# A change to a kernel

A Trainium2 kernel in raw Bass. Each change is traced through the code before it is run; then its result is given, and at the end why.

## The reference

~~~python
import numpy as np
import jax
import jax.numpy as jnp
def _softmax(x, axis=-1):
    return jax.nn.softmax(x, axis=axis)
def _gelu(x):
    return jax.nn.gelu(x, approximate=True)
def _silu(x):
    return jax.nn.silu(x)
def _sigmoid(x):
    return jax.nn.sigmoid(x)
def _layernorm(x, axis=-1, eps=1e-05):
    m = jnp.mean(x, axis=axis, keepdims=True)
    v = jnp.var(x, axis=axis, keepdims=True)
    return (x - m) / jnp.sqrt(v + eps)
def _scatter_add(tgt, idx, src, axis=0):
    return tgt.at[idx].add(src)
def _segment_sum(src, seg, n):
    return jax.ops.segment_sum(src, seg, n)
kernel_name = 'mk_adaln_ffn_d1_seqx_r8_d6c93b'
def setup_inputs(seed: int=0):
    np.random.seed(seed)
    _w = jnp.asarray
    def _rec_inputs():
        import jax
        import jax.numpy as jnp
        _rk = jax.random.key(seed)
        x = -7.109e-05 + 0.9999 * jax.random.normal(jax.random.fold_in(_rk, 1), (8, 128, 128), jnp.float32)
        _lenS = 128 - jax.random.randint(jax.random.fold_in(_rk, 7), (8,), 0, max(1, 128 // 4) + 1, jnp.int32)
        _lenS2 = 128 - jax.random.randint(jax.random.fold_in(_rk, 8), (8,), 0, max(1, 128 // 4) + 1, jnp.int32)
        itok_B_0_8 = jax.random.randint(jax.random.fold_in(_rk, 11), (8,), 0, 9, jnp.int32)
        return (x, itok_B_0_8)
    x, itok_B_0_8 = _rec_inputs()
    def _L0_cond_setup():
        import jax, jax.numpy as jnp
        import numpy as np
        LN_EPS = 1e-05
        key = jax.random.key(seed)
        ks = jax.random.split(key, 8)
        B, S, H, A, L = (32, 256, 128, 32, 10)
        return {'hidden_states': jax.random.normal(ks[0], (B, S, H), dtype=jnp.float32), 'language_ids': jax.random.randint(ks[1], (B,), 0, L, dtype=jnp.int64), 'W1': jax.random.normal(ks[2], (L, H, A), dtype=jnp.float32) * (1.0 / np.sqrt(H)), 'b1': jnp.zeros((L, A), dtype=jnp.float32), 'W2': jax.random.normal(ks[3], (L, A, H), dtype=jnp.float32) * (1.0 / np.sqrt(A)), 'b2': jnp.zeros((L, H), dtype=jnp.float32), 'gamma': jnp.ones((L, H), dtype=jnp.float32), 'beta': jnp.zeros((L, H), dtype=jnp.float32)}
    _L0_cond_all = _L0_cond_setup()
    _L0_cond_in = {k: v for k, v in _L0_cond_all.items() if k in ('W1', 'b1', 'W2', 'b2', 'gamma', 'beta')}
    del _L0_cond_all
    def _L0_ffn_setup():
        import jax, jax.numpy as jnp
        import numpy as np
        S, B, D, FF, E = (128, 2, 128, 256, 8)
        key = jax.random.key(seed)
        ks = jax.random.split(key, 8)
        s = 0.02
        return {'hidden_states': jax.random.normal(ks[0], (S, B, D), dtype=jnp.float32), 'router_w': jax.random.normal(ks[1], (E, D), dtype=jnp.float32) * s, 'expert_gate': jax.random.normal(ks[2], (E, D, FF), dtype=jnp.float32) * s, 'expert_up': jax.random.normal(ks[3], (E, D, FF), dtype=jnp.float32) * s, 'expert_down': jax.random.normal(ks[4], (E, FF, D), dtype=jnp.float32) * s, 'shared_gate': jax.random.normal(ks[5], (D, FF), dtype=jnp.float32) * s, 'shared_up': jax.random.normal(ks[6], (D, FF), dtype=jnp.float32) * s, 'shared_down': jax.random.normal(ks[7], (FF, D), dtype=jnp.float32) * s}
    _L0_ffn_all = _L0_ffn_setup()
    _L0_ffn_in = {k: v for k, v in _L0_ffn_all.items() if k in ('router_w', 'expert_gate', 'expert_up', 'expert_down', 'shared_gate', 'shared_up', 'shared_down')}
    del _L0_ffn_all
    return {'x': x, 'itok_B_0_8': itok_B_0_8, 'L0_cond_W1': _L0_cond_in['W1'], 'L0_cond_b1': _L0_cond_in['b1'], 'L0_cond_W2': _L0_cond_in['W2'], 'L0_cond_b2': _L0_cond_in['b2'], 'L0_cond_gamma': _L0_cond_in['gamma'], 'L0_cond_beta': _L0_cond_in['beta'], 'L0_ffn_router_w': _L0_ffn_in['router_w'], 'L0_ffn_expert_gate': _L0_ffn_in['expert_gate'], 'L0_ffn_expert_up': _L0_ffn_in['expert_up'], 'L0_ffn_expert_down': _L0_ffn_in['expert_down'], 'L0_ffn_shared_gate': _L0_ffn_in['shared_gate'], 'L0_ffn_shared_up': _L0_ffn_in['shared_up'], 'L0_ffn_shared_down': _L0_ffn_in['shared_down']}
def reference(x, itok_B_0_8, L0_cond_W1, L0_cond_b1, L0_cond_W2, L0_cond_b2, L0_cond_gamma, L0_cond_beta, L0_ffn_router_w, L0_ffn_expert_gate, L0_ffn_expert_up, L0_ffn_expert_down, L0_ffn_shared_gate, L0_ffn_shared_up, L0_ffn_shared_down):
    import jax
    import jax.numpy as jnp
    def _L0_cond_ref(hidden_states, language_ids, W1, b1, W2, b2, gamma, beta):
        import jax, jax.numpy as jnp
        import numpy as np
        LN_EPS = 1e-05
        w1 = W1[language_ids]
        w2 = W2[language_ids]
        h = jnp.einsum('bsh,bha->bsa', hidden_states, w1) + b1[language_ids][:, None, :]
        h = jax.nn.relu(h)
        adapted = jnp.einsum('bsa,bah->bsh', h, w2) + b2[language_ids][:, None, :]
        x = hidden_states + adapted
        mean = jnp.mean(x, axis=-1, keepdims=True)
        var = jnp.mean(jnp.square(x - mean), axis=-1, keepdims=True)
        normed = (x - mean) * jax.lax.rsqrt(var + LN_EPS)
        return normed * gamma[language_ids][:, None, :] + beta[language_ids][:, None, :]
    def _L0_ffn_ref(hidden_states, router_w, expert_gate, expert_up, expert_down, shared_gate, shared_up, shared_down):
        import jax, jax.numpy as jnp
        import numpy as np
        S, B, D, FF, E = (128, 2, 128, 256, 8)
        seq, bs, d = hidden_states.shape
        n_experts = expert_gate.shape[0]
        x = hidden_states.reshape(-1, d)
        logits = jnp.einsum('td,ed->te', x, router_w)
        top_logit = jnp.max(logits, axis=-1)
        top_idx = jnp.argmax(logits, axis=-1)
        score = jax.nn.sigmoid(top_logit)
        onehot = jax.nn.one_hot(top_idx, n_experts, dtype=x.dtype)
        xs = x * score[:, None]
        g = jnp.einsum('td,edf->etf', xs, expert_gate)
        u = jnp.einsum('td,edf->etf', xs, expert_up)
        h = jax.nn.silu(g) * u
        eo = jnp.einsum('etf,efd->etd', h, expert_down)
        moe_out = jnp.einsum('te,etd->td', onehot, eo)
        sh = jax.nn.silu(x @ shared_gate) * (x @ shared_up) @ shared_down
        return (moe_out + sh).reshape(seq, bs, d)
    x = x + _L0_ffn_ref(_L0_cond_ref(x, itok_B_0_8, L0_cond_W1, L0_cond_b1, L0_cond_W2, L0_cond_b2, L0_cond_gamma, L0_cond_beta), L0_ffn_router_w, L0_ffn_expert_gate, L0_ffn_expert_up, L0_ffn_expert_down, L0_ffn_shared_gate, L0_ffn_shared_up, L0_ffn_shared_down)
    return x
_drawn_inputs = setup_inputs
def setup_inputs(seed=0):
    import zlib
    import numpy as np
    out = dict(_drawn_inputs(seed))
    spreads = {'L0_cond_b1': (0.0, 0.8),
     'L0_cond_b2': (0.0, 0.8),
     'L0_cond_gamma': (1.0, 0.6),
     'L0_cond_beta': (0.0, 0.8)}
    factors = {'L0_cond_W1': 8.0,
     'L0_cond_W2': 8.0,
     'L0_ffn_router_w': 8.0,
     'L0_ffn_expert_gate': 8.0,
     'L0_ffn_expert_up': 8.0,
     'L0_ffn_expert_down': 8.0,
     'L0_ffn_shared_gate': 6.311,
     'L0_ffn_shared_up': 6.285,
     'L0_ffn_shared_down': 6.283}
    for name, (base, spread) in spreads.items():
        noise = np.random.default_rng([zlib.crc32(name.encode()), seed]).standard_normal(out[name].shape)
        drawn = base * np.exp(spread * noise) if base else spread * noise
        out[name] = jnp.asarray(drawn.astype(out[name].dtype))
    for name, factor in factors.items():
        out[name] = (out[name] * factor).astype(out[name].dtype)
    return out
~~~

## The kernel

This version passes the check below. Lines that stand in the diff are not repeated here, as marked.

~~~python
from contextlib import ExitStack
import concourse.bass as bass
from concourse import mybir
from concourse.alu_op_type import AluOpType as ALU
P = 128
F32 = mybir.dt.float32
BF16 = mybir.dt.bfloat16
I32 = mybir.dt.int32
U32 = mybir.dt.uint32
ACT = mybir.ActivationFunctionType
AX_X = mybir.AxisListType.X
LN_EPS = 1e-5
def adaln_moe_kernel(nc, x, ids, w1, b1, w2, b2, gamma, beta, router_w,
                     expert_gate, expert_up, expert_down, shared_gate, shared_up, shared_down, out):
    B, S, H = x.shape
    L, _, A = w1.shape
    E, _, FF = expert_gate.shape
    K2 = FF // P
    T = B * S
    assert S == P and H == P and K2 == 2
    GROUPS = 2
    GB = B // GROUPS
    OVER = (T - P) // P
    TILES = E + OVER
    ROW = H + 1
    NO_TOKEN = 4 * T
    slots_x = nc.dram_tensor("slots_x", (TILES * P, ROW), F32, kind="Internal").ap()
    slots_r = nc.dram_tensor("slots_r", (TILES * P, H), F32, kind="Internal").ap()
    out_rows = out.rearrange("b s h -> (b s) h")
    with ExitStack() as ctx:
        def sb(name, shape, dt=F32):
            return ctx.enter_context(nc.sbuf_tensor(name, shape, dt))
        def sem(name):
            return ctx.enter_context(nc.semaphore(name))
        bank = [ctx.enter_context(nc.psum_tensor(f"bank{i}", [P, 512], F32)) for i in range(8)]
        ident = sb("ident", [P, P])
# ... lines 37 to 45 stand in the diff
        ids_sb = sb("ids_sb", [L, B], I32)
        w1_all = sb("w1_all", [P, L, A])
        w2_all = sb("w2_all", [A + 1, L, H])
        b1_rows = sb("b1_rows", [L, A])
        gamma_rows = sb("gamma_rows", [L, H])
        beta_rows = sb("beta_rows", [L, H])
        rw_rows = sb("rw_rows", [E, H])
        gu_sh = sb("gu_sh", [P, 2, FF])
        down_sh = sb("down_sh", [P, K2, H])
        gu_ex = sb("gu_ex", [P, E, 2 * FF])
        down_ex = sb("down_ex", [P, E, K2, H])
        lang_hot = sb("lang_hot", [L, B])
        params = sb("params", [P, 3 * B + E])
        w1_sel = sb("w1_sel", [P, B, A])
        xT = sb("xT", [P, B, S])
        hT = sb("hT", [A + 1, B, S])
        v = sb("v", [P, B, H])
# ... lines 63 to 68 stand in the diff
        top = sb("top", [P, B])
        score = sb("score", [P, B])
# ... lines 71 to 91 stand in the diff
        sg = sb("sg", [P, 2, 512])
        hs = sb("hs", [P, K2, T])
        r_rows = sb("r_rows", [P, B, H])
        slot_x = sb("slot_x", [P, TILES, ROW])
        slot_r = sb("slot_r", [P, TILES, H])
        exT = sb("exT", [P, 2, P])
        eg = sb("eg", [P, 2, FF])
# ... lines 99 to 105 stand in the diff
        lang_hot_done, params_ps, params_done = sem("lang_hot_done"), sem("params_ps"), sem("params_done")
        w1_sel_done, xT_ps, xT_done = sem("w1_sel_done"), sem("xT_ps"), sem("xT_done")
        hT_ps, hT_done, ad_ps, v_done = sem("hT_ps"), sem("hT_done"), sem("ad_ps"), sem("v_done")
        stats_done, mv_done, std_done, rstd_done = sem("stats_done"), sem("mv_done"), sem("std_done"), sem("rstd_done")
# ... lines 110 to 115 stand in the diff
        sg_ps, su_ps, sg_done, hs_done = sem("sg_ps"), sem("su_ps"), sem("sg_done"), sem("hs_done")
        sd_ps, r_done = sem("sd_ps"), sem("r_done")
        X_PIECES = [(0, 1), (1, 4), (4, 9), (9, TILES)]
        R_PIECES = [(0, 4), (4, TILES)]
        slot_x_in = [sem(f"slot_x_in{i}") for i in range(len(X_PIECES))]
        slot_r_in = [sem(f"slot_r_in{i}") for i in range(len(R_PIECES))]
        exT_ps, exT_done, gu_ps, eg_done = sem("exT_ps"), sem("exT_done"), sem("gu_ps"), sem("eg_done")
        eh_done, ehT_ps, ehT_done = sem("eh_done"), sem("ehT_ps"), sem("ehT_done")
        y_ps, y_done = sem("y_ps"), sem("y_done")
# ... lines 125 to 130 stand in the diff
            xr = x.rearrange("b s h -> s b h")
# ... lines 132 to 142 stand in the diff
                         empty_row[:].unsqueeze(1).to_broadcast([P, TILES, ROW])).then_inc(fill_x, 16)
            sp.dma_start(gu_sh[:, 0, :], shared_gate).then_inc(sh_in, 16)
            sp.dma_start(gu_sh[:, 1, :], shared_up).then_inc(sh_in, 16)
            sp.dma_start(down_sh[:], shared_down.rearrange("(k p) h -> p k h", p=P)).then_inc(sh_in, 16)
            sp.dma_start(slots_r.rearrange("(j p) h -> p j h", p=P),
                         empty_row[:, 0:H].unsqueeze(1).to_broadcast([P, TILES, H])).then_inc(fill_r, 16)
            sp.dma_start(gu_ex[:, :, 0:FF], expert_gate.rearrange("e d f -> d e f")).then_inc(gu_in, 16)
            sp.dma_start(gu_ex[:, :, FF:2 * FF], expert_up.rearrange("e d f -> d e f")).then_inc(gu_in, 16)
            sp.dma_start(down_ex[:], expert_down.rearrange("e (k p) h -> p e k h", p=P)).then_inc(down_in, 16)
            sp.wait_ge(x_out, 16 * B)
            for i, (a, b) in enumerate(X_PIECES):
                sp.dma_start(slot_x[:, a:b, :], slots_x[a * P:b * P, :].rearrange("(j p) w -> p j w", p=P)
                             ).then_inc(slot_x_in[i], 16)
            sp.wait_ge(r_out, 16 * B)
            for i, (a, b) in enumerate(R_PIECES):
                sp.dma_start(slot_r[:, a:b, :], slots_r[a * P:b * P, :].rearrange("(j p) h -> p j h", p=P)
                             ).then_inc(slot_r_in[i], 16)
        @block.gpsimd
        def _(pool):
            nc.gpsimd.memset(ident[:], 0.0).then_inc(pool_const, 1)
            pool.wait_ge(pool_const, 1)
            nc.gpsimd.affine_select(out=ident[:], in_=ident[:], compare_op=ALU.not_equal, fill=1.0, base=0,
# ... lines 165 to 190 stand in the diff
                pool.wait_ge(x_rows_done, b + 1)
                nc.gpsimd.indirect_dma_start(
                    out=slots_x, out_offset=bass.IndirectOffsetOnAxis(ap=slot[:, b:b + 1], axis=0),
                    in_=x_rows[:, b, :], in_offset=None).then_inc(x_out, 16)
            pool.wait_ge(fill_r, 16)
            for b in range(B):
                pool.wait_ge(r_done, b // GB + 1)
                nc.gpsimd.indirect_dma_start(
                    out=slots_r, out_offset=bass.IndirectOffsetOnAxis(ap=slot[:, b:b + 1], axis=0),
                    in_=r_rows[:, b, :], in_offset=None).then_inc(r_out, 16)
            for j in range(TILES):
                pool.wait_ge(slot_x_in[piece_of(X_PIECES, j)], 16)
                pool.wait_ge(y_done, j + 1)
                nc.gpsimd.indirect_dma_start(
                    out=out_rows,
                    out_offset=bass.IndirectOffsetOnAxis(ap=slot_x[:, j, H:H + 1].bitcast(U32), axis=0),
                    in_=y[:, j % 4, :], in_offset=None, bounds_check=T - 1, oob_is_err=False,
                ).then_inc(y_out[j % 4], 16)
            for i in range(4):
# ... lines 210 to 228 stand in the diff
                    pe.wait_ge(w1_sel_done, b + 1)
# ... lines 230 to 236 stand in the diff
                for b in range(g * GB, (g + 1) * GB):
                    pe.wait_ge(hT_done, b + 1)
# ... lines 239 to 310 stand in the diff
                pe.wait_ge(ehT_done, j + 1)
# ... lines 312 to 335 stand in the diff
                    turn_h(j - 1)
        @block.scalar
        def _(act):
# ... lines 339 to 345 stand in the diff
            act.wait_ge(params_done, 1)
            for g in range(GROUPS):
                act.wait_ge(hT_ps, g + 1)
# ... lines 349 to 424 stand in the diff
                                    ALU.is_equal).then_inc(route, 1)
            dve.wait_ge(route, 1)
            nc.vector.tensor_tensor(ranked[:], is_top[:], rev[:].unsqueeze(1).to_broadcast([P, B, E]),
                                    ALU.mult).then_inc(route, 1)
# ... lines 429 to 503 stand in the diff
                if 2 <= j < TILES + 2:
                    finish(j - 2)
                if j <= TILES:
                    h_evacuate(j - 1)
_INS = ["x", "itok_B_0_8", "L0_cond_W1", "L0_cond_b1", "L0_cond_W2", "L0_cond_b2", "L0_cond_gamma", "L0_cond_beta",
        "L0_ffn_router_w", "L0_ffn_expert_gate", "L0_ffn_expert_up", "L0_ffn_expert_down",
        "L0_ffn_shared_gate", "L0_ffn_shared_up", "L0_ffn_shared_down"]
def kernel(**inputs):
    import numpy as _np
    import concourse.bacc as _bacc
    from concourse import mybir as _mybir
    from concourse.bass_utils import run_bass_kernel_spmd as _run
    nc = _bacc.Bacc("TRN2", target_bir_lowering=False, num_devices=1)
    arrays, args = {}, []
    for name in _INS:
        a = _np.ascontiguousarray(inputs[name])
        arrays[f"in_{name}_dram"] = a
        args.append(nc.dram_tensor(f"in_{name}_dram", a.shape, _mybir.dt.from_np(a.dtype), kind="ExternalInput").ap())
    out = nc.dram_tensor("out_dram", inputs["x"].shape, _mybir.dt.float32, kind="ExternalOutput").ap()
    adaln_moe_kernel(nc, *args, out)
    r = _run(nc, [arrays], core_ids=[0])
    return r.results[0]["out_dram"]
~~~

## The check

Each version is built for the chip and then run in the instruction-level simulator with its race detector on. The run must end, and the outputs must be finite and agree with the reference within bounds. A version can fail by a data race, a semaphore race, a deadlock, NaN or inf, wrong values, a read of memory that it has not written, or a refusal by the build. The simulator fills memory that was never written with NaN and refuses most reads of bytes that still belong to an earlier tile.

## Change 1, to the kernel above

~~~diff
--- before.py
+++ after.py
@@ -37,9 +37,11 @@
         tri = sb("tri", [P, P], BF16)
         ones = sb("ones", [P, P], BF16)
         rev = sb("rev", [P, E])
-        before = sb("before", [P, E, E])
-        thresholds = sb("thresholds", [P, OVER])
-        tile_no = sb("tile_no", [P, OVER])
+        before = sb("before", [E, E], BF16)
+        behind = sb("behind", [1, E], BF16)
+        thresholds = sb("thresholds", [E, OVER])
+        bounds = sb("bounds", [1, OVER, E - 1])
+        warm = sb("warm", [P, 512], BF16)
         lang_no = sb("lang_no", [P, 1])
         empty_row = sb("empty_row", [P, ROW])
         x_tok = sb("x_tok", [P, B, H])
@@ -63,6 +65,7 @@
         stats = sb("stats", [P, B, 6])
         mv = sb("mv", [P, B, 2])
         std = sb("std", [P, B])
+        eps = sb("eps", [P, 1])
         rstd = sb("rstd", [P, B])
         z = sb("z", [P, B, H])
         nT = sb("nT", [P, B, S])
@@ -71,21 +74,18 @@
         is_top = sb("is_top", [P, B, E])
         ranked = sb("ranked", [P, B, E])
         first = sb("first", [P, B])
-        hot = sb("hot", [P, B + 1, E], BF16)
-        over_k = sb("over_k", [P, E, OVER])
-        over_n = sb("over_n", [P, E])
-        over_m = sb("over_m", [P, E, E])
-        over_at = sb("over_at", [P, E])
-        shift0 = sb("shift0", [P, E])
-        shift = sb("shift", [P, E])
-        pos1 = sb("pos1", [P, B, E])
-        pos2 = sb("pos2", [P, B, E])
-        pos3 = sb("pos3", [P, B, E])
-        rank = sb("rank", [P, B])
-        slot_f = sb("slot_f", [P, B])
+        hot = sb("hot", [P, B, E], BF16)
+        over_k = sb("over_k", [E, OVER])
+        over_n = sb("over_n", [E, 1], BF16)
+        base = sb("base", [P, B])
+        place_hot = sb("place_hot", [P, B, E])
+        place = sb("place", [P, B])
+        slot_fix = sb("slot_fix", [P, B])
+        shift_hot = sb("shift_hot", [P, B, E])
+        shift = sb("shift", [P, B])
+        shifted = sb("shifted", [P, B])
         slot = sb("slot", [P, B], U32)
-        over_end = sb("over_end", [1, E])
-        past = sb("past", [1, OVER, E])
+        past = sb("past", [1, OVER, E - 1])
         over_ex_f = sb("over_ex_f", [1, OVER])
         over_ex = sb("over_ex", [1, OVER], I32)
         x_rows = sb("x_rows", [P, B, ROW])
@@ -99,7 +99,7 @@
         eh = sb("eh", [P, 2, FF])
         ehT = sb("ehT", [P, 2, K2, P])
         y = sb("y", [P, 4, H])
-        x_in = [sem(f"x_in{i}") for i in range(4)]
+        x_in = [sem(f"x_in{i}") for i in range(3)]
         ids_in, w1_in, w2_in, par_in = sem("ids_in"), sem("w1_in"), sem("w2_in"), sem("par_in")
         sh_in, gu_in, down_in = sem("sh_in"), sem("gu_in"), sem("down_in")
         pool_const, dve_const = sem("pool_const"), sem("dve_const")
@@ -110,6 +110,7 @@
         z_done, zT_ps, nT_done = sem("z_done"), sem("zT_ps"), sem("nT_done")
         logits_ps, top_done, score_done = sem("logits_ps"), sem("top_done"), sem("score_done")
         route, hot_done, pos_ps, pos_read = sem("route"), sem("hot_done"), sem("pos_ps"), sem("pos_read")
+        count_ps, over_n_done, shift_ps, warm_set = sem("count_ps"), sem("over_n_done"), sem("shift_ps"), sem("warm_set")
         slot_done, over_ex_done = sem("slot_done"), sem("over_ex_done")
         n_ps, x_rows_done = sem("n_ps"), sem("x_rows_done")
         fill_x, fill_r, x_out, r_out = sem("fill_x"), sem("fill_r"), sem("x_out"), sem("r_out")
@@ -125,6 +126,11 @@
         y_out = [sem(f"y_out{i}") for i in range(4)]
         def piece_of(pieces, j):
             return next(i for i, (a, b) in enumerate(pieces) if a <= j < b)
+        EX_X, EX_GU, EX_H, EX_Y = (2, 5), (0, 1), (4, 7), (3, 6)
+        SH_BANKS = [(0, 1), (4, 7)]
+        def load_languages(engine):
+            row = ids.rearrange("(a b) -> a b", a=1)
+            return [engine.value_load(row[0:1, b:b + 1], min_val=0, max_val=L - 1) for b in range(B)]
         block = ctx.enter_context(nc.Block())
         @block.sync
         def _(sp):
@@ -132,11 +138,10 @@
             sp.dma_start(x_tok[:, 0:2, :], xr[:, 0:2, :]).then_inc(x_in[0], 16)
             sp.dma_start(ids_sb[:], ids.rearrange("(a b) -> a b", a=1).to_broadcast([L, B])).then_inc(ids_in, 16)
             sp.dma_start(w1_all[:], w1.rearrange("l h a -> h l a")).then_inc(w1_in, 16)
-            sp.dma_start(x_tok[:, 4:6, :], xr[:, 4:6, :]).then_inc(x_in[2], 16)
+            sp.dma_start(x_tok[:, 4:8, :], xr[:, 4:8, :]).then_inc(x_in[2], 16)
             sp.dma_start(w2_all[A:A + 1, :, :], b2.rearrange("(a l) h -> a l h", a=1)).then_inc(w2_in, 16)
             sp.dma_start(gamma_rows[:], gamma).then_inc(par_in, 16)
             sp.dma_start(beta_rows[:], beta).then_inc(par_in, 16)
-            sp.dma_start(b1_rows[:], b1).then_inc(par_in, 16)
             sp.dma_start(rw_rows[:], router_w).then_inc(par_in, 16)
             sp.wait_ge(dve_const, 2)
             sp.dma_start(slots_x.rearrange("(j p) w -> p j w", p=P),
@@ -165,26 +170,27 @@
                                     pattern=[[-1, P]], channel_multiplier=1).then_inc(pool_const, 1)
             nc.gpsimd.iota(lang_no[:], [[0, 1]], base=0, channel_multiplier=1,
                            allow_small_or_imprecise_dtypes=True).then_inc(pool_const, 1)
-            pool.wait_ge(ids_in, 16)
-            lang = [nc.gpsimd.value_load(ids_sb[0:1, b:b + 1], min_val=0, max_val=L - 1) for b in range(B)]
+            lang = load_languages(pool)
             pool.wait_ge(w1_in, 16)
             for b in range(B):
                 nc.gpsimd.tensor_copy(w1_sel[:, b:b + 1, :], w1_all[:, bass.ds(lang[b], 1), :]).then_inc(w1_sel_done, 1)
             nc.gpsimd.memset(tri[:], 1.0).then_inc(pool_const, 1)
-            nc.gpsimd.memset(before[:], 1.0).then_inc(pool_const, 1)
+            nc.gpsimd.memset(before[:], float(P)).then_inc(pool_const, 1)
             pool.wait_ge(pool_const, 5)
             nc.gpsimd.affine_select(out=tri[:], in_=tri[:], compare_op=ALU.is_gt, fill=0.0, base=0,
                                     pattern=[[1, P]], channel_multiplier=-1).then_inc(pool_const, 1)
             nc.gpsimd.affine_select(out=before[:], in_=before[:], compare_op=ALU.is_gt, fill=0.0, base=0,
-                                    pattern=[[1, E], [-1, E]], channel_multiplier=0).then_inc(pool_const, 1)
+                                    pattern=[[1, E]], channel_multiplier=-1).then_inc(pool_const, 1)
             nc.gpsimd.iota(rev[:], [[-1, E]], base=E, channel_multiplier=0,
+                           allow_small_or_imprecise_dtypes=True).then_inc(pool_const, 1)
+            nc.gpsimd.iota(behind[:], [[-P, E]], base=P * (E - 1), channel_multiplier=0,
                            allow_small_or_imprecise_dtypes=True).then_inc(pool_const, 1)
             nc.gpsimd.iota(thresholds[:], [[P, OVER]], base=P, channel_multiplier=0,
                            allow_small_or_imprecise_dtypes=True).then_inc(pool_const, 1)
-            nc.gpsimd.iota(tile_no[:], [[1, OVER]], base=0, channel_multiplier=0,
+            nc.gpsimd.iota(bounds[:], [[P, OVER], [-P, E - 1]], base=P * (E - 2), channel_multiplier=0,
                            allow_small_or_imprecise_dtypes=True).then_inc(pool_const, 1)
             nc.gpsimd.iota(x_rows[:, :, H].bitcast(I32), [[P, B]], base=0, channel_multiplier=1).then_inc(pool_const, 1)
-            pool.wait_ge(pool_const, 11)
+            pool.wait_ge(pool_const, 12)
             pool.wait_ge(fill_x, 16)
             pool.wait_ge(slot_done, 1)
             for b in range(B):
@@ -210,19 +216,20 @@
                 pool.wait_ge(y_out[i], 16 * len(range(i, TILES, 4)))
         @block.tensor
         def _(pe):
+            def keep_warm(n):
+                for _ in range(n):
+                    nc.tensor.matmul(bank[7][:], warm[:, 0:P], warm[:], start=True, stop=True)
+            pe.wait_ge(warm_set, 1)
+            keep_warm(6)
             pe.wait_ge(pool_const, 2)
             for g in range(GROUPS):
                 for b in range(g * GB, (g + 1) * GB):
-                    if b % 2 == 0:
+                    if b in (0, 2, 4):
                         pe.wait_ge(x_in[b // 2], 16)
                     last = nc.tensor.transpose(bank[g][:, (b % GB) * S:(b % GB + 1) * S], x_tok[:, b, :], ident[:])
                 last.then_inc(xT_ps, 1)
-            pe.wait_ge(par_in, 64)
-            pe.wait_ge(lang_hot_done, 1)
-            nc.tensor.matmul(bank[7][:, 0:B], gamma_rows[:], lang_hot[:], start=True, stop=True)
-            nc.tensor.matmul(bank[7][:, B:2 * B], beta_rows[:], lang_hot[:], start=True, stop=True)
-            nc.tensor.matmul(bank[7][0:A, 2 * B:3 * B], b1_rows[:], lang_hot[:], start=True, stop=True)
-            nc.tensor.transpose(bank[7][:, 3 * B:3 * B + E], rw_rows[:], ident[0:E, 0:E]).then_inc(params_ps, 1)
+                if g == 0:
+                    keep_warm(3)
             for g in range(GROUPS):
                 pe.wait_ge(xT_done, g + 1)
                 for b in range(g * GB, (g + 1) * GB):
@@ -230,7 +237,14 @@
                     last = nc.tensor.matmul(bank[2 + g][0:A, (b % GB) * S:(b % GB + 1) * S], w1_sel[:, b, :],
                                             xT[:, b, :], start=True, stop=True)
                 last.then_inc(hT_ps, 1)
-            lang = [nc.tensor.value_load(ids_sb[0:1, b:b + 1], min_val=0, max_val=L - 1) for b in range(B)]
+                if g == 0:
+                    pe.wait_ge(par_in, 64)
+                    pe.wait_ge(lang_hot_done, 1)
+                    nc.tensor.matmul(bank[6][0:A, 2 * B:3 * B], b1_rows[:], lang_hot[:], start=True, stop=True)
+                    nc.tensor.matmul(bank[6][:, 0:B], gamma_rows[:], lang_hot[:], start=True, stop=True)
+                    nc.tensor.matmul(bank[6][:, B:2 * B], beta_rows[:], lang_hot[:], start=True, stop=True)
+                    nc.tensor.transpose(bank[6][:, 3 * B:3 * B + E], rw_rows[:], ident[0:E, 0:E]).then_inc(params_ps, 1)
+            lang = load_languages(pe)
             pe.wait_ge(w2_in, 32)
             pe.wait_ge(dve_const, 1)
             for g in range(GROUPS):
@@ -239,72 +253,74 @@
                     last = nc.tensor.matmul(bank[4 + g][:, (b % GB) * H:(b % GB + 1) * H], hT[:, b, :],
                                             w2_all[:, bass.ds(lang[b], 1), :], start=True, stop=True)
                 last.then_inc(ad_ps, 1)
-            pe.wait_ge(params_done, 1)
+            keep_warm(8)
             for g in range(GROUPS):
                 for b in range(g * GB, (g + 1) * GB):
                     pe.wait_ge(z_done, b + 1)
-                    last = nc.tensor.transpose(bank[6 + g][:, (b % GB) * S:(b % GB + 1) * S], z[:, b, :], ident[:])
+                    last = nc.tensor.transpose(bank[g][:, (b % GB) * S:(b % GB + 1) * S], z[:, b, :], ident[:])
                 last.then_inc(zT_ps, 1)
+                keep_warm(5)
             for b in range(B):
                 pe.wait_ge(nT_done, b + 1)
-                last = nc.tensor.matmul(bank[0][:, b * E:(b + 1) * E], nT[:, b, :], params[:, 3 * B:3 * B + E],
+                last = nc.tensor.matmul(bank[2][:, b * E:(b + 1) * E], nT[:, b, :], params[:, 3 * B:3 * B + E],
                                         start=True, stop=True)
             last.then_inc(logits_ps, 1)
             for g in range(GROUPS):
                 for b in range(g * GB, (g + 1) * GB):
-                    last = nc.tensor.transpose(bank[1 + g][:, (b % GB) * H:(b % GB + 1) * H], nT[:, b, :], ident[:])
+                    last = nc.tensor.transpose(bank[3 + 3 * g][:, (b % GB) * H:(b % GB + 1) * H], nT[:, b, :], ident[:])
                 last.then_inc(n_ps, 1)
-            def places():
-                pe.wait_ge(pool_const, 6)
-                pe.wait_ge(dve_const, 4)
-                pe.wait_ge(hot_done, 1)
-                nc.tensor.matmul(bank[3][:, 0:(B + 1) * E], tri[:], hot[:], start=True, stop=False,
-                                 skip_group_check=True)
-                for b in range(B):
-                    last = nc.tensor.matmul(bank[3][:, (b + 1) * E:(B + 1) * E], ones[:],
-                                            hot[:, b:b + 1, :].to_broadcast([P, B - b, E]),
-                                            start=False, stop=(b == B - 1), skip_group_check=True)
-                last.then_inc(pos_ps, 1)
+            pe.wait_ge(pool_const, 12)
+            pe.wait_ge(dve_const, 3)
+            pe.wait_ge(hot_done, 1)
+            for b in range(B):
+                last = nc.tensor.matmul(bank[7][0:E, 0:1], hot[:, b, :], ones[:, 0:1], start=(b == 0), stop=(b == B - 1))
+            last.then_inc(count_ps, 1)
+            nc.tensor.matmul(bank[2][:, 0:B * E], tri[:], hot[:], start=True, stop=False, skip_group_check=True)
+            for b in range(B - 1):
+                last = nc.tensor.matmul(bank[2][:, (b + 1) * E:B * E], ones[:],
+                                        hot[:, b:b + 1, :].to_broadcast([P, B - 1 - b, E]),
+                                        start=False, stop=(b == B - 2), skip_group_check=True)
+            last.then_inc(pos_ps, 1)
+            nc.tensor.matmul(bank[5][:, 0:E], ones[0:1, :], behind[:], start=True, stop=False)
+            pe.wait_ge(over_n_done, 1)
+            nc.tensor.matmul(bank[5][:, 0:E], over_n[:].to_broadcast([E, P]), before[:],
+                             start=False, stop=True).then_inc(shift_ps, 1)
             pe.wait_ge(sh_in, 48)
             for s in range(GROUPS):
                 for k in range(K2):
                     i = s * K2 + k
                     if i >= 2:
                         pe.wait_ge(hs_done, i - 1)
-                    nc.tensor.matmul(bank[4 + 2 * k][:], gu_sh[:, 0, k * P:(k + 1) * P],
-                                     nT[:, s * GB:(s + 1) * GB, :], start=True, stop=True).then_inc(sg_ps, 1)
-                    if i == 0:
-                        places()
-                    nc.tensor.matmul(bank[5 + 2 * k][:], gu_sh[:, 1, k * P:(k + 1) * P],
-                                     nT[:, s * GB:(s + 1) * GB, :], start=True, stop=True).then_inc(su_ps, 1)
+                    for u in range(2):
+                        nc.tensor.matmul(bank[SH_BANKS[k][u]][:], gu_sh[:, u, k * P:(k + 1) * P],
+                                         nT[:, s * GB:(s + 1) * GB, :], start=True, stop=True
+                                         ).then_inc(su_ps if u else sg_ps, 1)
             for g in range(GROUPS):
                 pe.wait_ge(hs_done, K2 * (g + 1))
-                if g == 0:
-                    pe.wait_ge(top_done, 1)
-                    pe.wait_ge(route, 1)
-                pe.wait_ge(x_rows_done, GB * (g + 1) if g == 0 else B)
+                pe.wait_ge(x_rows_done, GB * (g + 1))
                 for b in range(g * GB, (g + 1) * GB):
                     for k in range(K2):
-                        last = nc.tensor.matmul(bank[g][:, (b % GB) * H:(b % GB + 1) * H], hs[:, k, b * S:(b + 1) * S],
-                                                down_sh[:, k, :], start=(k == 0), stop=(k == K2 - 1))
+                        last = nc.tensor.matmul(bank[3 + 3 * g][:, (b % GB) * H:(b % GB + 1) * H],
+                                                hs[:, k, b * S:(b + 1) * S], down_sh[:, k, :],
+                                                start=(k == 0), stop=(k == K2 - 1))
                 last.then_inc(sd_ps, 1)
             def turn_x(j):
                 pe.wait_ge(slot_x_in[piece_of(X_PIECES, j)], 16)
                 if j >= 2:
                     pe.wait_ge(exT_done, j - 1)
-                nc.tensor.transpose(bank[2 + j % 2][:, 0:P], slot_x[:, j, 0:H], ident[:]).then_inc(exT_ps, 1)
+                nc.tensor.transpose(bank[EX_X[j % 2]][:, 0:P], slot_x[:, j, 0:H], ident[:]).then_inc(exT_ps, 1)
             def gate_up(j, e):
                 pe.wait_ge(exT_done, j + 1)
                 if j >= 2:
                     pe.wait_ge(eh_done, j - 1)
-                nc.tensor.matmul(bank[4 + j % 2][:], exT[:, j % 2, :], gu_ex[:, bass.ds(e, 1), :],
+                nc.tensor.matmul(bank[EX_GU[j % 2]][:], exT[:, j % 2, :], gu_ex[:, bass.ds(e, 1), :],
                                  start=True, stop=True).then_inc(gu_ps, 1)
             def turn_h(j):
                 pe.wait_ge(eh_done, j + 1)
                 if j >= 2:
                     pe.wait_ge(ehT_done, j - 1)
                 for k in range(K2):
-                    last = nc.tensor.transpose(bank[6 + j % 2][:, k * P:(k + 1) * P], eh[:, j % 2, k * P:(k + 1) * P],
+                    last = nc.tensor.transpose(bank[EX_H[j % 2]][:, k * P:(k + 1) * P], eh[:, j % 2, k * P:(k + 1) * P],
                                                ident[:])
                 last.then_inc(ehT_ps, 1)
             def down(j, e):
@@ -312,24 +328,22 @@
                 if j >= 2:
                     pe.wait_ge(y_done, j - 1)
                 for k in range(K2):
-                    last = nc.tensor.matmul(bank[j % 2][:, 0:H], ehT[:, j % 2, k, :], down_ex[:, bass.ds(e, 1), k, :],
+                    last = nc.tensor.matmul(bank[EX_Y[j % 2]][:, 0:H], ehT[:, j % 2, k, :], down_ex[:, bass.ds(e, 1), k, :],
                                             start=(k == 0), stop=(k == K2 - 1))
                 last.then_inc(y_ps, 1)
             expert = list(range(E))
             pe.wait_ge(over_ex_done, 1)
             expert += [nc.tensor.value_load(over_ex[0:1, i:i + 1], min_val=0, max_val=E - 1) for i in range(OVER)]
-            pe.wait_ge(x_rows_done, B)
-            pe.wait_ge(pos_read, 1)
             turn_x(0)
             pe.wait_ge(gu_in, 32)
             pe.wait_ge(down_in, 16)
             pe.wait_ge(hs_done, K2 * GROUPS)
             pe.wait_ge(r_done, GROUPS)
             for j in range(TILES + 2):
+                if j + 1 < TILES:
+                    turn_x(j + 1)
                 if j < TILES:
                     gate_up(j, expert[j])
-                if j + 1 < TILES:
-                    turn_x(j + 1)
                 if 2 <= j:
                     down(j - 2, expert[j - 2])
                 if 1 <= j <= TILES:
@@ -339,7 +353,9 @@
             xr = x.rearrange("b s h -> s b h")
             act.dma_start(x_tok[:, 2:4, :], xr[:, 2:4, :]).then_inc(x_in[1], 16)
             act.dma_start(w2_all[0:A, :, :], w2.rearrange("l a h -> a l h")).then_inc(w2_in, 16)
-            act.dma_start(x_tok[:, 6:8, :], xr[:, 6:8, :]).then_inc(x_in[3], 16)
+            act.dma_start(b1_rows[:], b1).then_inc(par_in, 16)
+            act.wait_ge(warm_set, 2)
+            nc.scalar.activation(std[:, 0:1], eps[:], ACT.Sqrt)
             for g in range(GROUPS):
                 act.wait_ge(xT_ps, g + 1)
                 nc.scalar.activation(xT[:, g * GB:(g + 1) * GB, :], bank[g][:], ACT.Copy).then_inc(xT_done, 1)
@@ -349,76 +365,82 @@
                 for b in range(g * GB, (g + 1) * GB):
                     nc.scalar.activation(hT[0:A, b, :], bank[2 + g][0:A, (b % GB) * S:(b % GB + 1) * S], ACT.Relu,
                                          bias=params[0:A, 2 * B + b:2 * B + b + 1]).then_inc(hT_done, 1)
+            act.wait_ge(params_done, 2)
             for g in range(GROUPS):
                 act.wait_ge(mv_done, (g + 1) * GB)
-                nc.scalar.activation(std[:, g * GB:(g + 1) * GB], mv[:, g * GB:(g + 1) * GB, 1], ACT.Sqrt
+                nc.scalar.activation(std[:, g * GB:(g + 1) * GB], mv[:, g * GB:(g + 1) * GB, 1], ACT.Sqrt, bias=eps[:]
                                      ).then_inc(std_done, 1)
-            for g in range(GROUPS):
                 act.wait_ge(zT_ps, g + 1)
                 for b in range(g * GB, (g + 1) * GB):
-                    nc.scalar.activation(nT[:, b, :], bank[6 + g][:, (b % GB) * S:(b % GB + 1) * S], ACT.Identity,
+                    nc.scalar.activation(nT[:, b, :], bank[g][:, (b % GB) * S:(b % GB + 1) * S], ACT.Identity,
                                          scale=params[:, b:b + 1], bias=params[:, B + b:B + b + 1]).then_inc(nT_done, 1)
             act.wait_ge(top_done, 1)
             nc.scalar.activation(score[:], top[:], ACT.Sigmoid).then_inc(score_done, 1)
             act.wait_ge(score_done, 1)
             for b in range(B):
                 act.wait_ge(n_ps, b // GB + 1)
-                nc.scalar.activation(x_rows[:, b, 0:H], bank[1 + b // GB][:, (b % GB) * H:(b % GB + 1) * H], ACT.Copy,
+                nc.scalar.activation(x_rows[:, b, 0:H], bank[3 + 3 * (b // GB)][:, (b % GB) * H:(b % GB + 1) * H], ACT.Copy,
                                      scale=score[:, b:b + 1]).then_inc(x_rows_done, 1)
             for i in range(GROUPS * K2):
                 act.wait_ge(sg_ps, i + 1)
                 if i >= 2:
                     act.wait_ge(hs_done, i - 1)
-                nc.scalar.activation(sg[:, i % 2, :], bank[4 + 2 * (i % K2)][:], ACT.Silu).then_inc(sg_done, 1)
+                nc.scalar.activation(sg[:, i % 2, :], bank[SH_BANKS[i % K2][0]][:], ACT.Silu).then_inc(sg_done, 1)
             def x_evacuate(j):
                 act.wait_ge(exT_ps, j + 1)
                 if j >= 2:
                     act.wait_ge(gu_ps, j - 1)
-                nc.scalar.activation(exT[:, j % 2, :], bank[2 + j % 2][:, 0:P], ACT.Copy).then_inc(exT_done, 1)
+                nc.scalar.activation(exT[:, j % 2, :], bank[EX_X[j % 2]][:, 0:P], ACT.Copy).then_inc(exT_done, 1)
             x_evacuate(0)
             for j in range(TILES):
                 act.wait_ge(gu_ps, j + 1)
                 if j >= 2:
                     act.wait_ge(eh_done, j - 1)
-                nc.scalar.activation(eg[:, j % 2, :], bank[4 + j % 2][:, 0:FF], ACT.Silu).then_inc(eg_done, 1)
+                nc.scalar.activation(eg[:, j % 2, :], bank[EX_GU[j % 2]][:, 0:FF], ACT.Silu).then_inc(eg_done, 1)
                 if j + 1 < TILES:
                     x_evacuate(j + 1)
         @block.vector
         def _(dve):
+            nc.vector.memset(warm[:], 0.0).then_inc(warm_set, 1)
+            nc.vector.memset(eps[:], LN_EPS).then_inc(warm_set, 1)
             nc.vector.memset(hT[A:A + 1, :, :], 1.0).then_inc(dve_const, 1)
             nc.vector.memset(empty_row[:, 0:H], 0.0)
             nc.vector.memset(empty_row[:, H:ROW].bitcast(I32), NO_TOKEN).then_inc(dve_const, 1)
             nc.vector.memset(ones[:], 1.0).then_inc(dve_const, 1)
-            nc.vector.memset(hot[:, B, :], 0.0).then_inc(dve_const, 1)
             dve.wait_ge(ids_in, 16)
             dve.wait_ge(pool_const, 3)
             nc.vector.tensor_scalar(lang_hot[:], ids_sb[:], lang_no[0:L, :], None, ALU.is_equal).then_inc(lang_hot_done, 1)
             dve.wait_ge(params_ps, 1)
-            nc.vector.tensor_copy(params[:, 0:2 * B], bank[7][:, 0:2 * B])
-            nc.vector.tensor_copy(params[0:A, 2 * B:3 * B], bank[7][0:A, 2 * B:3 * B])
-            nc.vector.tensor_copy(params[:, 3 * B:3 * B + E], bank[7][:, 3 * B:3 * B + E]).then_inc(params_done, 1)
-            for g in range(GROUPS):
+            nc.vector.tensor_copy(params[0:A, 2 * B:3 * B], bank[6][0:A, 2 * B:3 * B]).then_inc(params_done, 1)
+            nc.vector.tensor_copy(params[:, 0:2 * B], bank[6][:, 0:2 * B])
+            nc.vector.tensor_copy(params[:, 3 * B:3 * B + E], bank[6][:, 3 * B:3 * B + E]).then_inc(params_done, 1)
+            def add_x(g):
                 dve.wait_ge(ad_ps, g + 1)
                 nc.vector.tensor_tensor(v[:, g * GB:(g + 1) * GB, :], bank[4 + g][:],
                                         x_tok[:, g * GB:(g + 1) * GB, :], ALU.add).then_inc(v_done, 1)
+            def statistics(g):
                 dve.wait_ge(v_done, g + 1)
                 for b in range(g * GB, (g + 1) * GB):
                     nc.vector.bn_stats(stats[:, b, :], v[:, b, :]).then_inc(stats_done, 1)
                 for b in range(g * GB, (g + 1) * GB):
                     dve.wait_ge(stats_done, b + 1)
-                    nc.vector.bn_aggr(mv[:, b, :], stats[:, b, :]).then_inc(rstd_done, 1)
-                dve.wait_ge(rstd_done, GB * (g + 1) + g)
-                nc.vector.tensor_scalar(mv[:, g * GB:(g + 1) * GB, 1], mv[:, g * GB:(g + 1) * GB, 1], LN_EPS, None,
-                                        ALU.add).then_inc(mv_done, GB)
+                    nc.vector.bn_aggr(mv[:, b, :], stats[:, b, :]).then_inc(mv_done, 1)
+            def normalize(g):
                 dve.wait_ge(std_done, g + 1)
                 nc.vector.reciprocal(rstd[:, g * GB:(g + 1) * GB], std[:, g * GB:(g + 1) * GB]).then_inc(rstd_done, 1)
-                dve.wait_ge(rstd_done, (GB + 1) * (g + 1))
+                dve.wait_ge(rstd_done, g + 1)
                 for b in range(g * GB, (g + 1) * GB):
                     nc.vector.tensor_scalar(z[:, b, :], v[:, b, :], mv[:, b, 0:1], rstd[:, b:b + 1],
                                             ALU.subtract, ALU.mult).then_inc(z_done, 1)
+            add_x(0)
+            statistics(0)
+            add_x(1)
+            normalize(0)
+            statistics(1)
+            normalize(1)
             dve.wait_ge(logits_ps, 1)
-            dve.wait_ge(pool_const, 10)
-            logits = bank[0][:, 0:B * E].rearrange("p (b e) -> p b e", b=B)
+            dve.wait_ge(pool_const, 12)
+            logits = bank[2][:, 0:B * E].rearrange("p (b e) -> p b e", b=B)
             nc.vector.tensor_reduce(top[:], logits, AX_X, ALU.max).then_inc(top_done, 1)
             dve.wait_ge(top_done, 1)
             nc.vector.tensor_tensor(is_top[:], logits, top[:].unsqueeze(2).to_broadcast([P, B, E]),
@@ -429,75 +451,64 @@
             dve.wait_ge(route, 2)
             nc.vector.tensor_reduce(first[:], ranked[:], AX_X, ALU.max).then_inc(route, 1)
             dve.wait_ge(route, 3)
-            nc.vector.tensor_tensor(hot[:, 0:B, :], ranked[:], first[:].unsqueeze(2).to_broadcast([P, B, E]),
+            nc.vector.tensor_tensor(hot[:], ranked[:], first[:].unsqueeze(2).to_broadcast([P, B, E]),
                                     ALU.is_equal).then_inc(hot_done, 1)
+            nc.vector.tensor_scalar(base[:], first[:], -float(P), float(P * E), ALU.mult, ALU.add).then_inc(route, 1)
+            dve.wait_ge(count_ps, 1)
+            nc.vector.tensor_scalar(over_k[:], thresholds[:], bank[7][0:E, 0:1], None, ALU.is_lt, ALU.add,
+                                    accum_out=over_n[:]).then_inc(over_n_done, 1)
             dve.wait_ge(pos_ps, 1)
-            count = bank[3][:, B * E:(B + 1) * E]
-            nc.vector.tensor_tensor(over_k[:], count.unsqueeze(2).to_broadcast([P, E, OVER]),
-                                    thresholds[:].unsqueeze(1).to_broadcast([P, E, OVER]), ALU.is_gt).then_inc(route, 1)
-            dve.wait_ge(route, 4)
-            nc.vector.tensor_reduce(over_n[:], over_k[:], AX_X, ALU.add).then_inc(route, 1)
+            dve.wait_ge(hot_done, 1)
+            before_me = bank[2][:, 0:B * E].rearrange("p (b e) -> p b e", b=B)
+            nc.vector.tensor_tensor(place_hot[:], before_me, hot[:], ALU.mult).then_inc(pos_read, 1)
+            dve.wait_ge(pos_read, 1)
+            nc.vector.tensor_reduce(place[:], place_hot[:], AX_X, ALU.add).then_inc(route, 1)
+            dve.wait_ge(shift_ps, 1)
+            nc.vector.tensor_tensor(shift_hot[:], hot[:], bank[5][:, 0:E].unsqueeze(1).to_broadcast([P, B, E]),
+                                    ALU.mult).then_inc(route, 1)
             dve.wait_ge(route, 5)
-            nc.vector.tensor_tensor(over_m[:], before[:], over_n[:].unsqueeze(1).to_broadcast([P, E, E]),
-                                    ALU.mult).then_inc(route, 1)
+            nc.vector.tensor_tensor(slot_fix[:], place[:], base[:], ALU.add).then_inc(route, 1)
             dve.wait_ge(route, 6)
-            nc.vector.tensor_reduce(over_at[:], over_m[:], AX_X, ALU.add).then_inc(route, 1)
-            dve.wait_ge(route, 7)
-            nc.vector.tensor_tensor(shift0[:], over_at[:], rev[:], ALU.add).then_inc(route, 1)
+            nc.vector.tensor_reduce(shift[:], shift_hot[:], AX_X, ALU.add).then_inc(route, 1)
             dve.wait_ge(route, 8)
-            nc.vector.tensor_scalar(shift[:], shift0[:], -1.0, float(P), ALU.add, ALU.mult).then_inc(route, 1)
+            nc.vector.scalar_tensor_tensor(out=shifted[:], in0=place[:], scalar=float(P), in1=shift[:],
+                                           op0=ALU.is_ge, op1=ALU.mult).then_inc(route, 1)
             dve.wait_ge(route, 9)
-            place = bank[3][:, 0:B * E].rearrange("p (b e) -> p b e", b=B)
-            nc.vector.scalar_tensor_tensor(out=pos1[:], in0=place, scalar=float(P) - 0.5,
-                                           in1=shift[:].unsqueeze(1).to_broadcast([P, B, E]),
-                                           op0=ALU.is_gt, op1=ALU.mult).then_inc(route, 1)
+            nc.vector.tensor_tensor(slot[:], slot_fix[:], shifted[:], ALU.add).then_inc(slot_done, 1)
+            nc.vector.tensor_tensor(past[:], bank[5][0:1, 1:E].unsqueeze(1).to_broadcast([1, OVER, E - 1]), bounds[:],
+                                    ALU.is_le).then_inc(route, 1)
             dve.wait_ge(route, 10)
-            nc.vector.tensor_tensor(pos2[:], pos1[:], place, ALU.add).then_inc(pos_read, 1)
-            dve.wait_ge(pos_read, 1)
-            nc.vector.tensor_tensor(pos3[:], pos2[:], hot[:, 0:B, :], ALU.mult).then_inc(route, 1)
+            nc.vector.tensor_reduce(over_ex_f[:], past[:], AX_X, ALU.add).then_inc(route, 1)
             dve.wait_ge(route, 11)
-            nc.vector.tensor_reduce(rank[:], pos3[:], AX_X, ALU.add).then_inc(route, 1)
-            dve.wait_ge(route, 12)
-            nc.vector.scalar_tensor_tensor(out=slot_f[:], in0=first[:], scalar=-float(P), in1=rank[:],
-                                           op0=ALU.mult, op1=ALU.add).then_inc(route, 1)
-            dve.wait_ge(route, 13)
-            nc.vector.tensor_scalar(slot[:], slot_f[:], float(P * E), None, ALU.add).then_inc(slot_done, 1)
-            nc.vector.tensor_tensor(over_end[:], over_at[0:1, :], over_n[0:1, :], ALU.add).then_inc(route, 1)
-            dve.wait_ge(route, 14)
-            nc.vector.tensor_tensor(past[:], tile_no[0:1, :].unsqueeze(2).to_broadcast([1, OVER, E]),
-                                    over_end[:].unsqueeze(1).to_broadcast([1, OVER, E]), ALU.is_ge).then_inc(route, 1)
-            dve.wait_ge(route, 15)
-            nc.vector.tensor_reduce(over_ex_f[:], past[:], AX_X, ALU.add).then_inc(route, 1)
-            dve.wait_ge(route, 16)
-            nc.vector.tensor_scalar(over_ex[:], over_ex_f[:], float(E - 1), None, ALU.min).then_inc(over_ex_done, 1)
+            nc.vector.tensor_copy(over_ex[:], over_ex_f[:]).then_inc(over_ex_done, 1)
             for i in range(GROUPS * K2):
                 s, k = i // K2, i % K2
                 dve.wait_ge(sg_done, i + 1)
                 dve.wait_ge(su_ps, i + 1)
-                nc.vector.tensor_tensor(hs[:, k, s * 512:(s + 1) * 512], sg[:, i % 2, :], bank[5 + 2 * k][:],
+                nc.vector.tensor_tensor(hs[:, k, s * 512:(s + 1) * 512], sg[:, i % 2, :], bank[SH_BANKS[k][1]][:],
                                         ALU.mult).then_inc(hs_done, 1)
             for g in range(GROUPS):
                 dve.wait_ge(sd_ps, g + 1)
-                nc.vector.tensor_tensor(r_rows[:, g * GB:(g + 1) * GB, :], bank[g][:],
+                nc.vector.tensor_tensor(r_rows[:, g * GB:(g + 1) * GB, :], bank[3 + 3 * g][:],
                                         x_tok[:, g * GB:(g + 1) * GB, :], ALU.add).then_inc(r_done, 1)
             def gated(j):
                 dve.wait_ge(eg_done, j + 1)
                 if j >= 2:
                     dve.wait_ge(ehT_ps, j - 1)
-                nc.vector.tensor_tensor(eh[:, j % 2, :], eg[:, j % 2, :], bank[4 + j % 2][:, FF:2 * FF],
+                nc.vector.tensor_tensor(eh[:, j % 2, :], eg[:, j % 2, :], bank[EX_GU[j % 2]][:, FF:2 * FF],
                                         ALU.mult).then_inc(eh_done, 1)
             def finish(j):
                 dve.wait_ge(y_ps, j + 1)
                 dve.wait_ge(slot_r_in[piece_of(R_PIECES, j)], 16)
                 if j >= 4:
                     dve.wait_ge(y_out[j % 4], 16 * (j // 4))
-                nc.vector.tensor_tensor(y[:, j % 4, :], bank[j % 2][:, 0:H], slot_r[:, j, :],
+                nc.vector.tensor_tensor(y[:, j % 4, :], bank[EX_Y[j % 2]][:, 0:H], slot_r[:, j, :],
                                         ALU.add).then_inc(y_done, 1)
             def h_evacuate(j):
                 dve.wait_ge(ehT_ps, j + 1)
                 if j >= 2:
                     dve.wait_ge(y_ps, j - 1)
-                nc.vector.tensor_copy(ehT[:, j % 2, :, :], bank[6 + j % 2][:, 0:FF]).then_inc(ehT_done, 1)
+                nc.vector.tensor_copy(ehT[:, j % 2, :, :], bank[EX_H[j % 2]][:, 0:FF]).then_inc(ehT_done, 1)
             for j in range(1, TILES + 3):
                 if j <= TILES:
                     gated(j - 1)
~~~

### Trace

1. Inventory, in diff order.
 - Buffers: `before` becomes [E,E] bf16; new `behind`, `bounds`, `warm`, `eps`; thresholds [E,OVER]; routing temporaries replaced; `over_n` becomes [E,1] bf16; `hot` loses its extra row.
 - Semaphores: three `x_in`; new `count_ps`, `over_n_done`, `shift_ps`, `warm_set`.
 - `load_languages` reads `ids` in DRAM. Banks: `EX_X`, `EX_GU`, `EX_H`, `EX_Y`, `SH_BANKS`.
 - SP: x 4:8 in one DMA, b1 moved to ACT. Pool: new iotas, total 12.
 - PE: warm matmuls in bank 7, params in bank 6, z transposes in 0/1, logits in 2, n in 3/6, counts in 7, places in 2, shifts in 5; `turn_x` ahead of `gate_up`.
 - ACT: early Sqrt, eps as bias, per-group order. DVE: split normalization, rewritten routing chain.

2. Input semaphores. x_in[0] covers tokens 0:2, x_in[1] 2:4 (ACT), x_in[2] 4:8. PE waits at b = 0, 2, 4 on indices 0, 1, 2, so b = 6, 7 are covered. `par_in`: gamma, beta and router give 48, b1 on ACT gives 16; `wait_ge(par_in, 64)` needs all four. Closed.

3. Constant counts. Pool: ident 1, select 2, lang_no 3, tri 4, before 5, two selects 7, rev 8, behind 9, thresholds 10, bounds 11, row ids 12. All later waits are 12. DVE constants: hT 1, empty_row 2, ones 3; SP waits 2, PE waits 1 and 3. With the memset of `hot` row B gone, nothing reads that row.

4. `value_load` from DRAM. Is it ordered and legal? `ids` is an external input that nobody writes, so removing Pool's `ids_in` wait leaves no race; DVE still waits `ids_in` for `ids_sb`. The offset b and bounds 0..L-1 are right. The Trainium skill does not say whether a register load may take DRAM; this remains a small build risk.

5. Bank 7. `keep_warm` reads `warm` after `warm_set` 1 and writes bank 7 several times. Params moved to bank 6, so the first reader of bank 7 is `over_k`, after `count_ps`. The count group starts at b=0 and stops at b=7, into [0:8, 0:1], with no warm matmul inside. The next writer is shared i=1, u=1, behind `pe.wait_ge(over_n_done, 1)`, which follows that read. Closed.

6. Bank 6 and params. Four complete products go to disjoint columns 0:32, and a start clears bits, not data. DVE copies b1 (`params_done` 1), then gamma/beta, then router (2). ACT waits 1 for the Relu bias, 2 before Identity. PE's logits read router columns after `nT_done`, which ACT raises only after 2. n transposes into bank 6 come later still. The unsignalled middle copy precedes the second increment on DVE's strict FIFO, and the increment fires at completion of an instruction behind it.

7. Adapter. PE: `hT_ps` 1, then waits for `lang_hot_done`, then raises `params_ps`. DVE raises lang_hot from ids and pool_const 3 without needing PE. ACT finishes both xT copies, whose transposes come first, then waits params. No cycle.

8. Early Sqrt writes std[:,0:1] from eps after `warm_set` 2, with no increment. Can it land after the real write? The real write waits `mv_done`, reached through PE's wait on `xT_done`, an increment of a later ACT instruction in the strict FIFO. Its value is sqrt(1e-5), finite. Closed.

9. Normalization. DVE: add_x(0), stats(0), add_x(1), normalize(0), stats(1), normalize(1). `bn_aggr` raises `mv_done` to 4 then 8, as ACT waits. `std_done` 1 and 2; `rstd_done` 1 and 2. z reads mv after `std_done`, which implies mv. ACT's group 1 Sqrt waits behind group 0's nT, which needs zT_ps 1 from z_done 4 from normalize(0); that does not need std group 1. normalize(1) follows. eps as bias equals the removed addition.

10. Banks 0 to 5 before routing. z transposes in 0/1 follow `xT_done`; logits in 2 and n in 3 follow `hT_done` 8; bank 5's ad data was read by add_x(1) before z_done 8. Logits in bank 2 are read by top and is_top; the tri matmul waits `hot_done`, downstream of both through `top_done` and `route`.

11. Places. The tri matmul covers columns 0:64; b=0 adds to 8:64, b=6 adds to 56:64. Each block gets all earlier b. Start occurs only once in bank 2, so nothing is cleared midway.

12. Shifts. `before[p,e]` is 128 where e-p>0. `behind[e]` = 128(7-e), exact in bf16. Bank 5 = 128(7-e) + 128·(overflow tiles of experts below e). The old shift was (over_at + 8-e - 1)·128: equal. K=1 then K=8 operands both start at partition 0, one group, start then stop.

13. `over_n`. `thresholds < count`, k=0..6, thresholds 128..896: the old `count > threshold`. The pointer scalar is [8,1] fp32 in PSUM, the tensor input SBUF. accum_out sums at most 7 ones, exact in bf16. Would the builder refuse a bf16 accumulator output, or `None` with op1 add? The printed lines give no check; the value is safe, the acceptance uncertain.

14. Route counts: is_top 1, ranked 2, first 3, base 4, place 5, shift_hot 6, slot_fix 7, shift 8, shifted 9, past 10, over_ex_f 11. Waits 5, 6, 8, 9, 10, 11 each cover their operands; place_hot has `pos_read` 1; hot has `hot_done`.

15. Slot values. base = 1024 - 128·(8-e) = 128e. For place 5: 128e+5. For place 130: 128e+130+128(7-e)+128·over_at = 1024+2+128·over_at. Right. bounds[k,e-1] = 128(k+7-e), so shift[e] <= bound means over_at[e] <= k; counting e=1..7 gives finished experts among 0..6, already capped at 7.

16. Reuse of banks 2 and 5 by experts. turn_x(0) writes bank 2 and turn_x(1) bank 5. The removed `pos_read` and `x_rows_done` waits are covered: `over_ex_done` follows both bank reads, and x_rows data reaches `slot_x` through slot_x_in. Banks 3/6 for shared down wait x_rows_done 4 and 8.

17. Shared banks. i=0 uses 0/1, i=1 uses 4/7, i=2 returns to 0/1 after hs_done 1, i=3 after 2. ACT reads 0 or 4, DVE 1 or 7, so no collision. Expert banks 0,1,4,7 wait hs_done 4; 3,6 wait r_done 2.

18. Expert order. j=0: turn_x(1), gate_up(0) on exT_done 1. j=1: turn_x(2) needs exT_done 1, gate_up(1) needs 2, raised after gu_ps 1. Middle j=7: turn_x(8) needs exT_done 7, which ACT gives after gu_ps 6 and 7 at most. Last j=14: gate_up needs exT_done 15, posted after gu_ps 14. Drain at j=15,16 only does turn_h and down. No cycle.

19. Weighing. Values, orders and banks close. The riskiest new access is the reuse of bank 5 by turn_x(1), closed by `pe.wait_ge(over_ex_done, 1)`. What remains is builder acceptance of a DRAM register load and a bf16 accumulator output. Forecast: it passes.

Verdict before the run: it passes the check (chance of passing: 83 in 100).

### Result

The version passed the check.

## Why change 1 passed

A near version gave wrong values:

~~~text
output 0 (8, 128, 128): relative error 4.688e-01 (under 2e-2 is asked for); farthest at (2, 101, 20): -69.47792053222656 for 1.5923718214035034
~~~

From that version to this one:

~~~diff
--- before.py
+++ after.py
@@ -490,5 +490,5 @@
             for g in range(GROUPS):
                 dve.wait_ge(sd_ps, g + 1)
-                nc.vector.tensor_tensor(r_rows[:, g * GB:(g + 1) * GB, :], bank[g][:],
+                nc.vector.tensor_tensor(r_rows[:, g * GB:(g + 1) * GB, :], bank[3 + 3 * g][:],
                                         x_tok[:, g * GB:(g + 1) * GB, :], ALU.add).then_inc(r_done, 1)
             def gated(j):
~~~

The shared down product moved with the bank plan. PE writes it to `bank[3 + 3 * g]`, 3 for g=0 and 6 for g=1, and then raises `sd_ps`. The rule comes from the code: the reader behind that semaphore must name the same bank. `nc.vector.tensor_tensor(r_rows[:, g * GB:(g + 1) * GB, :], bank[3 + 3 * g][:],` does.

The near version kept `bank[g][:]` there. `sd_ps` was still honoured, but banks 0 and 1 then held the shared gate and up products of i=2 (`SH_BANKS[0]` is `(0, 1)`). Those were added to `x_tok` and carried through `slots_r` into the output.

Nothing else objected. i=2 is issued before the down products, DVE reaches the `r_rows` reads only after its own `hs` loop, which has waited for `sg_done` 4 and `su_ps` 4, and the expert writes to banks 0 and 1 wait for `r_done` 2. The stale read is therefore ordered, initialized and finite, which fits the message: relative error 4.688e-01 and no race or NaN. The message names no line; the one-line difference pins it. The decomposition of the single value -69.47792053222656 is not run.

Reuse of banks 3 and 6 is also guarded: PE waits for `x_rows_done` 4 and 8 before the down products, and for `r_done` 2 before the experts.

The trace in hindsight. The forecast was right. Steps 10, 16 and 17 carried the bank plan: step 16 gives "Banks 3/6 for shared down wait x_rows_done 4 and 8", and step 17 "3,6 wait r_done 2". Both recount correctly. They check who may overwrite those banks. No step quotes the `r_rows` read or matches its bank to the down product, the very line in which the near version differs, so that risk was closed only by implication. Steps 4 and 13 left acceptance by the build open; the pass settles that the register load from `ids` in DRAM and the bf16 `accum_out` of `over_n` are accepted by this build and simulator, not that a chip was run.

To carry over. When a change renumbers PSUM banks, pair each product's writer with the bank its reader names, as well as the waits: a reader left on the old bank behind a correct semaphore can give ordered, finite, wrong values.
